# Rework of the vector engine's order of work, the final layer norm and the output stores in a fused ViT block (embedding, attention, expert layer)

A Trainium2 kernel in raw Bass, reviewed for correctness before it was run.

## The reference

~~~python
import numpy as np
import jax
import jax.numpy as jnp
def _softmax(x, axis=-1):
    return jax.nn.softmax(x, axis=axis)
def _gelu(x):
    return jax.nn.gelu(x, approximate=True)
def _silu(x):
    return jax.nn.silu(x)
def _sigmoid(x):
    return jax.nn.sigmoid(x)
def _layernorm(x, axis=-1, eps=1e-05):
    m = jnp.mean(x, axis=axis, keepdims=True)
    v = jnp.var(x, axis=axis, keepdims=True)
    return (x - m) / jnp.sqrt(v + eps)
def _scatter_add(tgt, idx, src, axis=0):
    return tgt.at[idx].add(src)
def _segment_sum(src, seg, n):
    return jax.ops.segment_sum(src, seg, n)
kernel_name = 'mk_vit_tower_postln_d1_tok_img768_r4_e30c38'
def setup_inputs(seed: int=0):
    np.random.seed(seed)
    _w = jnp.asarray
    def _rec_inputs():
        import jax
        import jax.numpy as jnp
        _rk = jax.random.key(seed)
        x = -0.00016672 + 0.999947 * jax.random.normal(jax.random.fold_in(_rk, 1), (16, 3, 96, 96), jnp.float32)
        return x
    x = _rec_inputs()
    def _L0_tok_setup():
        import jax, jax.numpy as jnp
        import numpy as np
        IMAGE_SIZE = 96
        PATCH = 16
        EMBED = 192
        NUM_PATCHES = (IMAGE_SIZE // PATCH) ** 2
        PATCH_DIM = PATCH * PATCH * 3
        def _patchify(x, patch):
            b, c, h, w = x.shape
            nh, nw = (h // patch, w // patch)
            x = x.reshape(b, c, nh, patch, nw, patch)
            x = x.transpose(0, 2, 4, 1, 3, 5)
            return x.reshape(b, nh * nw, c * patch * patch)
        key = jax.random.key(seed)
        k1, k2, k3, k4, k5 = jax.random.split(key, 5)
        x = jax.random.normal(k1, (64, 3, IMAGE_SIZE, IMAGE_SIZE), dtype=jnp.float32)
        W_emb = jax.random.normal(k2, (PATCH_DIM, EMBED), dtype=jnp.float32) * 0.02
        b_emb = jnp.zeros((EMBED,), dtype=jnp.float32)
        pos_embedding = jax.random.normal(k3, (1, NUM_PATCHES + 1, EMBED), dtype=jnp.float32) * 0.02
        cls_token = jax.random.normal(k4, (1, 1, EMBED), dtype=jnp.float32) * 0.02
        return {'x': x, 'W_emb': W_emb, 'b_emb': b_emb, 'pos_embedding': pos_embedding, 'cls_token': cls_token}
    _L0_tok_all = _L0_tok_setup()
    _L0_tok_in = {k: v for k, v in _L0_tok_all.items() if k in ('W_emb', 'b_emb', 'pos_embedding', 'cls_token')}
    del _L0_tok_all
    def _L0_attn_setup():
        import jax, jax.numpy as jnp
        import numpy as np
        D_IN = 192
        N_HEADS = 12
        HEAD_DIM = 192 // N_HEADS
        B, S = (4, 512)
        key = jax.random.key(seed)
        ks = jax.random.split(key, 10)
        sc = 0.02
        x = jax.random.normal(ks[0], (B, S, D_IN), dtype=jnp.float32)
        Wq = jax.random.normal(ks[1], (N_HEADS, D_IN, HEAD_DIM), dtype=jnp.float32) * sc
        Wk = jax.random.normal(ks[2], (N_HEADS, D_IN, HEAD_DIM), dtype=jnp.float32) * sc
        Wv = jax.random.normal(ks[3], (N_HEADS, D_IN, HEAD_DIM), dtype=jnp.float32) * sc
        bq = jax.random.normal(ks[4], (N_HEADS, HEAD_DIM), dtype=jnp.float32) * sc
        bk = jax.random.normal(ks[5], (N_HEADS, HEAD_DIM), dtype=jnp.float32) * sc
        bv = jax.random.normal(ks[6], (N_HEADS, HEAD_DIM), dtype=jnp.float32) * sc
        Wo = jax.random.normal(ks[7], (N_HEADS * HEAD_DIM, N_HEADS * HEAD_DIM), dtype=jnp.float32) * sc
        bo = jax.random.normal(ks[8], (N_HEADS * HEAD_DIM,), dtype=jnp.float32) * sc
        return {'x': x, 'Wq': Wq, 'Wk': Wk, 'Wv': Wv, 'bq': bq, 'bk': bk, 'bv': bv, 'Wo': Wo, 'bo': bo}
    _L0_attn_all = _L0_attn_setup()
    _L0_attn_in = {k: v for k, v in _L0_attn_all.items() if k in ('Wq', 'Wk', 'Wv', 'bq', 'bk', 'bv', 'Wo', 'bo')}
    del _L0_attn_all
    def _L0_ffn_setup():
        import jax, jax.numpy as jnp
        import numpy as np
        ALPHA = 1.702
        LIMIT = 7.0
        TOP_K = 2
        B, S, H, E, I = (2, 256, 192, 8, 192)
        key = jax.random.key(seed)
        ks = jax.random.split(key, 7)
        scale = 0.02
        return {'hidden_states': jax.random.normal(ks[0], (B, S, H), dtype=jnp.float32), 'Wr': jax.random.normal(ks[1], (H, E), dtype=jnp.float32) * scale, 'br': jax.random.normal(ks[2], (E,), dtype=jnp.float32) * scale, 'Wgu': jax.random.normal(ks[3], (E, H, 2 * I), dtype=jnp.float32) * scale, 'bgu': jax.random.normal(ks[4], (E, 2 * I), dtype=jnp.float32) * scale, 'Wd': jax.random.normal(ks[5], (E, I, H), dtype=jnp.float32) * scale, 'bd': jax.random.normal(ks[6], (E, H), dtype=jnp.float32) * scale}
    _L0_ffn_all = _L0_ffn_setup()
    _L0_ffn_in = {k: v for k, v in _L0_ffn_all.items() if k in ('Wr', 'br', 'Wgu', 'bgu', 'Wd', 'bd')}
    del _L0_ffn_all
    return {'x': x, 'L0_tok_W_emb': _L0_tok_in['W_emb'], 'L0_tok_b_emb': _L0_tok_in['b_emb'], 'L0_tok_pos_embedding': _L0_tok_in['pos_embedding'], 'L0_tok_cls_token': _L0_tok_in['cls_token'], 'L0_attn_Wq': _L0_attn_in['Wq'], 'L0_attn_Wk': _L0_attn_in['Wk'], 'L0_attn_Wv': _L0_attn_in['Wv'], 'L0_attn_bq': _L0_attn_in['bq'], 'L0_attn_bk': _L0_attn_in['bk'], 'L0_attn_bv': _L0_attn_in['bv'], 'L0_attn_Wo': _L0_attn_in['Wo'], 'L0_attn_bo': _L0_attn_in['bo'], 'L0_ffn_Wr': _L0_ffn_in['Wr'], 'L0_ffn_br': _L0_ffn_in['br'], 'L0_ffn_Wgu': _L0_ffn_in['Wgu'], 'L0_ffn_bgu': _L0_ffn_in['bgu'], 'L0_ffn_Wd': _L0_ffn_in['Wd'], 'L0_ffn_bd': _L0_ffn_in['bd']}
def reference(x, L0_tok_W_emb, L0_tok_b_emb, L0_tok_pos_embedding, L0_tok_cls_token, L0_attn_Wq, L0_attn_Wk, L0_attn_Wv, L0_attn_bq, L0_attn_bk, L0_attn_bv, L0_attn_Wo, L0_attn_bo, L0_ffn_Wr, L0_ffn_br, L0_ffn_Wgu, L0_ffn_bgu, L0_ffn_Wd, L0_ffn_bd):
    import jax
    import jax.numpy as jnp
    def _L0_tok_ref(x, W_emb, b_emb, pos_embedding, cls_token):
        import jax, jax.numpy as jnp
        import numpy as np
        IMAGE_SIZE = 96
        PATCH = 16
        EMBED = 192
        NUM_PATCHES = (IMAGE_SIZE // PATCH) ** 2
        PATCH_DIM = PATCH * PATCH * 3
        def _patchify(x, patch):
            b, c, h, w = x.shape
            nh, nw = (h // patch, w // patch)
            x = x.reshape(b, c, nh, patch, nw, patch)
            x = x.transpose(0, 2, 4, 1, 3, 5)
            return x.reshape(b, nh * nw, c * patch * patch)
        b = x.shape[0]
        patches = _patchify(x, PATCH)
        tok = jnp.einsum('bnd,de->bne', patches, W_emb) + b_emb
        cls = jnp.broadcast_to(cls_token, (b, 1, EMBED))
        tok = jnp.concatenate([cls, tok], axis=1)
        return tok + pos_embedding[:, :tok.shape[1], :]
    def _L0_attn_ref(x, Wq, Wk, Wv, bq, bk, bv, Wo, bo):
        import jax, jax.numpy as jnp
        import numpy as np
        D_IN = 192
        N_HEADS = 12
        HEAD_DIM = 192 // N_HEADS
        B, S = (4, 512)
        b, n, _ = x.shape
        q = jnp.einsum('bnd,hdk->bhnk', x, Wq) + bq[None, :, None, :]
        k = jnp.einsum('bnd,hdk->bhnk', x, Wk) + bk[None, :, None, :]
        v = jnp.einsum('bnd,hdk->bhnk', x, Wv) + bv[None, :, None, :]
        scores = jnp.einsum('bhqk,bhsk->bhqs', q, k)
        causal = jnp.tril(jnp.ones((n, n), dtype=bool))
        scores = jnp.where(causal[None, None, :, :], scores, -jnp.inf)
        scale = 1.0 / jnp.sqrt(jnp.asarray(HEAD_DIM, dtype=scores.dtype))
        weights = jax.nn.softmax(scores * scale, axis=-1)
        ctx = jnp.einsum('bhqs,bhsk->bhqk', weights, v)
        ctx = ctx.transpose(0, 2, 1, 3).reshape(b, n, N_HEADS * HEAD_DIM)
        return ctx @ Wo + bo
    def _L0_ffn_ref(hidden_states, Wr, br, Wgu, bgu, Wd, bd):
        import jax, jax.numpy as jnp
        import numpy as np
        ALPHA = 1.702
        LIMIT = 7.0
        TOP_K = 2
        B, S, H, E, I = (2, 256, 192, 8, 192)
        logits = jnp.einsum('bsh,he->bse', hidden_states, Wr) + br
        topk_vals, topk_idx = jax.lax.top_k(logits, TOP_K)
        router_scores = jax.nn.softmax(topk_vals, axis=-1)
        gu = jnp.einsum('bsh,ehf->bsef', hidden_states, Wgu) + bgu
        gu = jnp.minimum(gu, LIMIT)
        gate = gu[..., :I]
        up = jnp.maximum(gu[..., I:], -LIMIT)
        glu = gate * jax.nn.sigmoid(gate * ALPHA)
        activated = (up + 1.0) * glu
        down = jnp.einsum('bsei,eih->bseh', activated, Wd) + bd
        sel = jnp.take_along_axis(down, topk_idx[..., None], axis=2)
        output = jnp.sum(sel * router_scores[..., None], axis=2)
        return output
    h = _L0_tok_ref(x, L0_tok_W_emb, L0_tok_b_emb, L0_tok_pos_embedding, L0_tok_cls_token)
    h = _layernorm(h + _L0_attn_ref(h, L0_attn_Wq, L0_attn_Wk, L0_attn_Wv, L0_attn_bq, L0_attn_bk, L0_attn_bv, L0_attn_Wo, L0_attn_bo), axis=-1)
    h = _layernorm(h + _L0_ffn_ref(h, L0_ffn_Wr, L0_ffn_br, L0_ffn_Wgu, L0_ffn_bgu, L0_ffn_Wd, L0_ffn_bd), axis=-1)
    return h
_drawn_inputs = setup_inputs
def setup_inputs(seed=0):
    import zlib
    import numpy as np
    out = dict(_drawn_inputs(seed))
    spreads = {'L0_tok_b_emb': (0.0, 0.1)}
    factors = {'L0_attn_Wq': 8.0,
     'L0_attn_Wk': 8.0,
     'L0_attn_bq': 64.0,
     'L0_attn_bk': 64.0,
     'L0_ffn_br': 8.0,
     'L0_ffn_bgu': 24.173,
     'L0_ffn_bd': 3.964}
    for name, (base, spread) in spreads.items():
        noise = np.random.default_rng([zlib.crc32(name.encode()), seed]).standard_normal(out[name].shape)
        drawn = base * np.exp(spread * noise) if base else spread * noise
        out[name] = jnp.asarray(drawn.astype(out[name].dtype))
    for name, factor in factors.items():
        out[name] = (out[name] * factor).astype(out[name].dtype)
    return out
~~~

## The kernel before

This version passed the check below.

Parts that the change does not touch are left out, as marked.

~~~python
from contextlib import ExitStack
import concourse.bass as bass
from concourse import mybir
F32 = mybir.dt.float32
F32R = mybir.dt.float32r
BF16 = mybir.dt.bfloat16
U32 = mybir.dt.uint32
ALU = mybir.AluOpType
ACT = mybir.ActivationFunctionType
AX_X = mybir.AxisListType.X
P = 128
IMAGES, SEQ, D = 16, 37, 192
TOKENS = IMAGES * SEQ
HALF = TOKENS // 2
DB = D - P
PATCH_DIM = 768
CHUNKS = PATCH_DIM // P
HEADS, HD = 12, 16
PAIRS, MEMBERS = IMAGES // 2, 2
QG = 3
QH = HEADS // QG
VG = 4
VH = HEADS // VG
VW = 64
PAIR_TOKENS = MEMBERS * SEQ
SCORES = HEADS * SEQ
KEYS = VH * SEQ
EXPERTS, INNER = 8, 192
FT = EXPERTS * INNER // P
TILES = 5
PADDED = TILES * P
LAST = TOKENS - (TILES - 1) * P
PARTS = [(0, 2), (2, 5)]
X_RING = 4
LOTS = 6
TL = FT // LOTS
LOT_GU = TL * P
LOT = 4 * LOT_GU + TL * D
PIECES = 2 * LOTS
PIECE = LOT // 2
STAGES = 4
ATT_SCALE = 0.25
ALPHA, LIMIT, EPS = 1.702, 7.0, 1e-5
MASKED = -1e37
_COLS = [("pos_a", SEQ), ("pos_b", SEQ), ("bemb_a", 1), ("bemb_b", 1), ("cls_a", 1), ("cls_b", 1),
# ... lines 46 to 48 left out
COL = {}
# ... lines 50 to 53 left out
SMALL = _at
# ... lines 55 to 57 left out
def build_program(nc, x_t, w_emb, small, w_qk, w_v, w_o, sel, w_experts, out):
    with ExitStack() as ctx:
        def sb(stack, name, shape, dt=F32):
            return stack.enter_context(nc.sbuf_tensor(name, shape, dt))
        def sem(name):
            return ctx.enter_context(nc.semaphore(name))
# ... lines 64 to 110 left out
        with ExitStack() as att:
# ... lines 112 to 117 left out
            with ExitStack() as proj:
# ... lines 119 to 121 left out
                h_alo = sb(proj, "h_alo", [P, TOKENS], F32R)
                h_bst = sb(proj, "h_bst", [P, TOKENS], F32R)
                all_keys = sb(proj, "all_keys", [P, 2, PAIRS, SEQ])
            shifted = sb(att, "shifted", [PAIR_TOKENS, 2, SCORES])
            expd = sb(att, "expd", [PAIR_TOKENS, 2, SCORES])
            probs = sb(att, "probs", [PAIR_TOKENS, 2, SCORES])
            probs_t = sb(att, "probs_t", [KEYS, 2, VG, PAIR_TOKENS])
            top_score = sb(att, "top_score", [PAIR_TOKENS, 2, HEADS])
            prob_sum = sb(att, "prob_sum", [PAIR_TOKENS, 2, HEADS])
            prob_inv = sb(att, "prob_inv", [PAIR_TOKENS, 2, HEADS])
            NMAX = part_range(1)[1]
            GU_RING, RING = 5, 5
            gate = sb(att, "gate", [P, GU_RING, NMAX])
            up = sb(att, "up", [P, GU_RING, NMAX])
        sig = sb(ctx, "sig", [P, RING, NMAX])
        spread = sb(ctx, "spread", [P, RING, NMAX])
        sig_w = sb(ctx, "sig_w", [P, RING, NMAX])
        glu = sb(ctx, "glu", [P, RING, NMAX])
        hid = sb(ctx, "hid", [P, RING, NMAX])
        hid_hi = sb(ctx, "hid_hi", [P, RING, NMAX], F32R)
        hid_lo = sb(ctx, "hid_lo", [P, RING, NMAX], F32R)
        y2 = sb(ctx, "y2", [P, TILES, D])
        result = sb(ctx, "result", [P, TILES, D])
        bank = [ctx.enter_context(nc.psum_tensor(f"bank{i}", [P, 512], F32)) for i in range(8)]
        x_in = [sem(f"x_in{c}") for c in range(CHUNKS)]
        we_first_in, we_in, small_in, wqk_in, wv_in, wo_in, sel_in = (
            sem(n) for n in ("we_first_in", "we_in", "small_in", "wqk_in", "wv_in", "wo_in", "sel_in"))
        stage_in = [sem(f"stage_in{i}") for i in range(PIECES)]
        out_done = [sem(f"out_done{i}") for i in range(TILES)]
        warm_done = sem("warm_done")
        zeros_done = sem("zeros_done")
        zero_fill = sem("zero_fill")
        pool_zero = sem("pool_zero")
        prep_done = sem("prep_done")
        x_hi_done, x_lo_done = sem("x_hi_done"), sem("x_lo_done")
        we_hi_done, we_lo_done = sem("we_hi_done"), sem("we_lo_done")
        emb_chunk, emb_done = sem("emb_chunk"), sem("emb_done")
        res_done, h_hi_done, h_lo_done = sem("res_done"), sem("h_hi_done"), sem("h_lo_done")
        wqk_hi_done, wqk_lo_done = sem("wqk_hi_done"), sem("wqk_lo_done")
        qk_ps, q_done, k_done, all_keys_done = (sem(n) for n in ("qk_ps", "q_done", "k_done", "all_keys_done"))
        rep_done, v_ps, v_done = sem("rep_done"), sem("v_ps"), sem("v_done")
        scores_ps, top_done, shift_done, exp_done = (
            sem(n) for n in ("scores_ps", "top_done", "shift_done", "exp_done"))
        sum_done, inv_done, probs_done = sem("sum_done"), sem("inv_done"), sem("probs_done")
        probs_ps, probs_t_done, ctx_ps, ctx_done = (
            sem(n) for n in ("probs_ps", "probs_t_done", "ctx_ps", "ctx_done"))
        y_ps, stats_done, mv_done, std_done, rstd_done, h1_done = (
            sem(n) for n in ("y_ps", "stats_done", "mv_done", "std_done", "rstd_done", "h1_done"))
# ... lines 170 to 174 left out
        split_hi, split_done = sem("split_hi"), sem("split_done")
        wv_hi_done, wv_lo_done, sel_done = sem("wv_hi_done"), sem("wv_lo_done"), sem("sel_done")
        spread_ps, gate_ps, up_ps = sem("spread_ps"), sem("gate_ps"), sem("up_ps")
        spread_done, gate_done, up_done, sig_done = (
            sem(n) for n in ("spread_done", "gate_done", "up_done", "sig_done"))
        sigw_done, glu_done, hid_done = sem("sigw_done"), sem("glu_done"), sem("hid_done")
        hid_hi_done, hid_lo_done, down_ps = sem("hid_hi_done"), sem("hid_lo_done"), sem("down_ps")
        y2_done, stats2_done, mv2_done, std2_done, rstd2_done, result_done = (
            sem(n) for n in ("y2_done", "stats2_done", "mv2_done", "std2_done", "rstd2_done", "result_done"))
        def col(name, rows=P):
            a, b = COL[name]
            return sm[0:rows, a:b]
        units = [(part, t) for part in range(2) for t in range(FT)]
        UNITS = len(units)
        SPREAD = (2, 3, (8, 13))
        HIDDEN = (4, 4, (9, 14, 18))
        LO = (5, 5, (10, 15, 19))
        DOWN = (6, 6, (11, 16, 20))
        def due(u, step):
            lag, first, sooner = step
            def upto(v):
                return min(UNITS, v + 1 - lag + sum(v >= c for c in sooner)) if v >= first else 0
            return range(upto(u - 1), upto(u))
        GLU_ON_DVE = 2
        LAST_STEP = UNITS + DOWN[0] - len(DOWN[2])
        FIRST_PART_DOWN = next(u for u in range(LAST_STEP) if FT - 1 in due(u, DOWN))
        def tiles_down(u):
            return sum(PARTS[part][1] - PARTS[part][0] for part, _ in units[:u + 1])
        def acc(i):
            rows = LAST if i == TILES - 1 else P
            j = i % 2
            return bank[DOWN_BANK[i // 2]][0:rows, j * D:(j + 1) * D]
        def expert_weights(t, half):
            at = (t % TL) * P
            return [slice((2 * r + half) * LOT_GU + at, (2 * r + half) * LOT_GU + at + P) for r in range(2)]
        def down_weights(t):
            at = 4 * LOT_GU + (t % TL) * D
            return slice(at, at + D)
        QK_BANK = (5, 6, 7, 4, 0, 1)
        SCORES_BANK, VALUES_BANK, PROBS_BANK, CTX_BANK = (6, 7), (4, 2), 5, 3
        Y_BANK = (0, 1, 7, 5, 3)
        H1T_BANK = ((2, 0), (5, 7))
        ROUTER_BANK = (4, 5)
        GATE_BANK, UP_BANK, SPREAD_BANK = (0, 2), (1, 6), 3
        DOWN_BANK = (4, 5, 7)
        WARM_UP = 9
        POSITIONS = 16
        PREP = 21
# ... lines 223 to 226 left out
        def by_pair(t):
            return t.rearrange("d (p m k) -> d p m k", p=PAIRS // 2, m=MEMBERS)
        block = ctx.enter_context(nc.Block())
        @block.sync
        def _(sp):
            sp.dma_start(we_raw[:, 0, :], w_emb[:, 0, :]).then_inc(we_first_in, 16)
            for c in range(CHUNKS):
                sp.dma_start(x_raw[:, c, :], x_t[:, c, :]).then_inc(x_in[c], 16)
                if c == 0:
                    sp.dma_start(we_raw[:, 1:, :], w_emb[:, 1:, :]).then_inc(we_in, 16)
            sp.dma_start(wqk_raw[:], w_qk).then_inc(wqk_in, 16)
            sp.dma_start(sm[:], small).then_inc(small_in, 16)
            sp.dma_start(wv_raw[:], w_v).then_inc(wv_in, 16)
            sp.dma_start(sel_raw[:], sel).then_inc(sel_in, 16)
            for k in range(PIECES):
                if k >= STAGES:
                    sp.wait_ge(split_done, k - STAGES + 1)
                sp.dma_start(stage[:, k % STAGES, :], w_experts[:, k // 2, k % 2 * PIECE:(k % 2 + 1) * PIECE])\
                    .then_inc(stage_in[k], 16)
                if k == STAGES - 1:
                    sp.dma_start(wo_sb[:], w_o).then_inc(wo_in, 16)
            for i in range(TILES):
                rows = LAST if i == TILES - 1 else P
                sp.wait_ge(result_done, i + 1)
                sp.dma_start(out[i * P:i * P + rows, :], result[0:rows, i, :]).then_inc(out_done[i], 16)
            for i in range(TILES):
                sp.wait_ge(out_done[i], 16)
        @block.gpsimd
        def _(pool):
            pool.memset(wqk_hi[:].bitcast(F32), 0.0).then_inc(pool_zero, 1)
            for c in range(CHUNKS):
                pool.wait_ge(we_first_in if c == 0 else we_in, 16)
                pool.tensor_scalar(we_hi[:, c, :], we_raw[:, c, :], 1.0, 1.0, ALU.mult, ALU.mult)\
                    .then_inc(we_hi_done, 1)
                pool.wait_ge(we_hi_done, c + 1)
                pool.tensor_tensor(we_lo[:, c, :], we_raw[:, c, :], we_hi[:, c, :].bitcast(F32),
                                   ALU.subtract).then_inc(we_lo_done, 1)
            pool.wait_ge(wqk_in, 16)
            pool.wait_ge(pool_zero, 1)
            pool.wait_ge(zero_fill, 1)
            for w in range(2):
                for r in range(2):
# ... lines 269 to 272 left out
                    pool.tensor_tensor(wqk_lo[:, w, r, :, DB:2 * DB], src, dst.bitcast(F32),
                                       ALU.subtract).then_inc(wqk_lo_done, 1)
            pool.memset(queries[:], 0.0).then_inc(pool_zero, 1)
            needs = ((2, 0), (2, 2), (4, 4))
# ... lines 277 to 284 left out
            pool.tensor_scalar(sel_sb[:], sel_raw[:], 1.0, 1.0, ALU.mult, ALU.mult).then_inc(sel_done, 1)
            pool.memset(ctx_t[:, :, TOKENS:PADDED], 0.0).then_inc(pool_zero, 1)
            pool.wait_ge(emb_done, 4)
            pool.wait_ge(wqk_lo_done, 4)
            pool.wait_ge(wv_lo_done, 1)
            pool.wait_ge(sel_done, 1)
            def split_lo(k):
                lot, cols = k // 2, slice(k % 2 * PIECE, (k % 2 + 1) * PIECE)
                pool.wait_ge(split_hi, k + 1)
                pool.tensor_tensor(experts_lo[:, lot, cols], stage[:, k % STAGES, :],
                                   experts_hi[:, lot, cols].bitcast(F32), ALU.subtract).then_inc(split_done, 1)
            split_lo(0)
            split_lo(1)
            for p in range(PAIRS):
                pool.wait_ge(exp_done, p + 1)
                pool.wait_ge(inv_done, p + 1)
                if p >= 2:
                    pool.wait_ge(probs_ps, p - 1)
                pool.tensor_tensor(
                    probs[:, p % 2, :].rearrange("q (h k) -> q h k", h=HEADS),
# ... lines 305 to 328 left out
        def _(act):
            def deviations(*tiles):
                for i in tiles:
                    act.wait_ge(mv_done, i + 1)
                    act.activation(std[:, i:i + 1], mv[:, i, 1:2], ACT.Sqrt, bias=eps[:]).then_inc(std_done, 1)
            def h1_rounded(part):
                c0 = PARTS[part][0] * P
# ... lines 336 to 360 left out
            act.wait_ge(wv_in, 16)
            act.activation(wv_hi[:], wv_raw[:], ACT.Copy).then_inc(wv_hi_done, 1)
            for n in range(4):
                half, res, dst = n % 2, (res_a, res_b)[n // 2], (h_ahi[:], h_bst[0:DB, :])[n // 2]
# ... lines 365 to 367 left out
            def split_hi_piece(k):
                lot, cols = k // 2, slice(k % 2 * PIECE, (k % 2 + 1) * PIECE)
                act.wait_ge(stage_in[k], 16)
                act.activation(experts_hi[:, lot, cols], stage[:, k % STAGES, :], ACT.Copy).then_inc(split_hi, 1)
            act.wait_ge(emb_done, 4)
            split_hi_piece(0)
# ... lines 374 to 382 left out
                src = qk_bank(g, 0)
                for m in range(MEMBERS):
                    rows = slice(m * DB, (m + 1) * DB)
                    act.activation(queries[rows, g, :, m * SEQ:(m + 1) * SEQ], src[rows], ACT.Identity,
                                   bias=sm[rows, COL["bq"][0] + g:COL["bq"][0] + g + 1]).then_inc(q_done, 1)
            for p in range(PAIRS + 3):
                if p < PAIRS:
                    act.wait_ge(shift_done, p + 1)
                    if p >= 2:
                        act.wait_ge(probs_done, p - 1)
                    act.activation(expd[:, p % 2, :], shifted[:, p % 2, :], ACT.Exp, scale=ATT_SCALE)\
                        .then_inc(exp_done, 1)
                if 2 <= p < PAIRS + 2:
                    q = p - 2
                    act.wait_ge(probs_ps, q + 1)
                    if q >= 2:
                        act.wait_ge(ctx_ps, q - 1)
                    act.activation(probs_t[:, q % 2].rearrange("k g q -> k (g q)"),
                                   bank[PROBS_BANK][0:KEYS, 0:VG * PAIR_TOKENS], ACT.Copy)\
                        .then_inc(probs_t_done, 1)
                if p >= 3:
                    q = p - 3
                    act.wait_ge(ctx_ps, q + 1)
                    for c in range(2):
                        act.activation(ctx_t[:, c, q * PAIR_TOKENS:(q + 1) * PAIR_TOKENS],
                                       bank[CTX_BANK][:, c * PAIR_TOKENS:(c + 1) * PAIR_TOKENS], ACT.Identity,
                                       bias=sm[:, COL["bv"][0] + c:COL["bv"][0] + c + 1]).then_inc(ctx_done, 1)
                if p < PAIRS - 1:
                    split_hi_piece(p + 2)
                if p == PAIRS - 1:
                    deviations(0)
                if p == PAIRS:
                    deviations(1)
# ... lines 416 to 419 left out
            def hidden_hi(u):
# ... lines 421 to 423 left out
                if u >= RING:
                    act.wait_ge(down_ps, tiles_down(u - RING))
                act.activation(hid_hi[:, r, 0:n], hid[:, r, 0:n], ACT.Copy).then_inc(hid_hi_done, 1)
            for u in range(LAST_STEP):
# ... lines 428 to 441 left out
                    route_rounded(0)
                    h1_rounded(1)
                if u == 11:
                    route_rounded(1)
                for v in due(u, SPREAD):
                    n = part_range(units[v][0])[1]
                    act.wait_ge(spread_ps, v + 1)
                    if v >= RING:
                        act.wait_ge(sigw_done, v - RING + 1)
                    act.activation(spread[:, v % RING, 0:n], bank[SPREAD_BANK][:, 0:n], ACT.Copy)\
                        .then_inc(spread_done, 1)
                for v in due(u, HIDDEN):
                    if v == UNITS - 1:
                        act.wait_ge(mv2_done, 2)
                        act.activation(std[:, 0:2], mv[:, 0:2, 1], ACT.Sqrt, bias=eps[:]).then_inc(std2_done, 1)
                    hidden_hi(v)
                if u == 8:
                    shares(1)
            act.wait_ge(mv2_done, TILES)
            act.activation(std[:, 2:TILES], mv[:, 2:TILES, 1], ACT.Sqrt, bias=eps[:]).then_inc(std2_done, 1)
        @block.vector
        def _(dve):
            dve.memset(zeros_bf[:], 0.0).then_inc(zeros_done, 1)
            dve.memset(eps[:], EPS).then_inc(prep_done, 1)
            dve.memset(route_st[:].bitcast(F32), 0.0).then_inc(prep_done, 1)
            dve.memset(res_a[:, TOKENS:PADDED], 0.0).then_inc(prep_done, 1)
            dve.memset(res_b[:, TOKENS:PADDED], 0.0).then_inc(prep_done, 1)
            for e in range(EXPERTS):
                dve.memset(expert_ids[:, e:e + 1], float(e)).then_inc(prep_done, 1)
            dve.memset(wqk_lo[:].bitcast(F32), 0.0).then_inc(zero_fill, 1)
            for c in range(CHUNKS):
                dve.wait_ge(x_hi_done, c + 1)
                if c >= X_RING:
                    dve.wait_ge(emb_chunk, c - X_RING + 1)
                dve.tensor_tensor(x_lo[:, c % X_RING, :], x_raw[:, c, :], x_hi[:, c % X_RING, :].bitcast(F32),
                                  ALU.subtract).then_inc(x_lo_done, 1)
            dve.wait_ge(wv_hi_done, 1)
            dve.tensor_tensor(wv_lo[:], wv_raw[:], wv_hi[:].bitcast(F32), ALU.subtract)\
                .then_inc(wv_lo_done, 1)
            dve.wait_ge(small_in, 16)
            for part, rows in (("a", P), ("b", DB)):
                pos, bias, cls = (col(f"{n}_{part}", rows) for n in ("pos", "bemb", "cls"))
                dve.tensor_scalar(pos[:, 1:SEQ], pos[:, 1:SEQ], bias, None, ALU.add).then_inc(prep_done, 1)
                dve.tensor_scalar(pos[:, 0:1], pos[:, 0:1], cls, None, ALU.add).then_inc(prep_done, 1)
            dve.wait_ge(prep_done, POSITIONS)
            def embedded(n):
                half, res, rows, part = n % 2, (res_a, res_b)[n // 2], (P, DB)[n // 2], "ab"[n // 2]
                dve.wait_ge(emb_done, n + 1)
                dve.tensor_tensor(
                    res[:, half * HALF:(half + 1) * HALF].rearrange("d (b k) -> d b k", k=SEQ),
                    bank[n][0:rows, 0:HALF].rearrange("d (b k) -> d b k", k=SEQ),
                    col(f"pos_{part}", rows).unsqueeze(1).broadcast_to([rows, IMAGES // 2, SEQ]),
                    ALU.add).then_inc(res_done, 1)
            def rests(n):
                half, res = n % 2, (res_a, res_b)[n // 2]
                hi, lo = ((h_ahi[:], h_alo[:]), (h_bst[0:DB, :], h_bst[DB:P, :]))[n // 2]
                dve.wait_ge(res_done, n + 1)
                dve.wait_ge(h_hi_done, n + 1)
                dve.tensor_tensor(slots(lo, half), by_pair(res[:, half * HALF:(half + 1) * HALF]),
                                  slots(hi.bitcast(F32), half), ALU.subtract).then_inc(h_lo_done, 1)
            for n in range(5):
                if n < 4:
# ... lines 504 to 506 left out
            dve.memset(values[:, :, :, :, VH * HD:VW], 0.0).then_inc(zero_fill, 1)
            dve.tensor_copy(ident_bf[:], col("ident")).then_inc(prep_done, 1)
            dve.tensor_copy(causal_bf[:], col("causal")).then_inc(prep_done, 1)
            dve.tensor_scalar(bu1[:], col("bu"), 1.0, None, ALU.add).then_inc(prep_done, 1)
            wr = sm[:, COL["wr_a"][0]:COL["wr_b"][1]]
            dve.tensor_copy(wr_hi[:], wr).then_inc(prep_done, 1)
            dve.tensor_copy(bd_hi[:], col("bd", 40)).then_inc(prep_done, 1)
            dve.wait_ge(prep_done, PREP)
            dve.tensor_tensor(wr_lo[:], wr, wr_hi[:].bitcast(F32), ALU.subtract).then_inc(prep_done, 1)
            dve.tensor_tensor(bd_lo[:], col("bd", 40), bd_hi[:].bitcast(F32), ALU.subtract)\
                .then_inc(prep_done, 1)
# ... lines 518 to 535 left out
            def pair_step(p):
# ... lines 537 to 545 left out
                if p < PAIRS:
# ... lines 547 to 549 left out
                    dve.tensor_tensor(by_head(shifted[:, p % 2, :]), src,
                                      top_score[:, p % 2, :].unsqueeze(2).broadcast_to([PAIR_TOKENS, HEADS, SEQ]),
                                      ALU.subtract).then_inc(shift_done, 1)
                if p >= 1:
                    dve.wait_ge(sum_done, q + 1)
                    if q >= 2:
                        dve.wait_ge(probs_done, q - 1)
                    dve.reciprocal(prob_inv[:, q % 2, :], prob_sum[:, q % 2, :]).then_inc(inv_done, 1)
            def norm_stats(i):
                dve.wait_ge(y_ps, i + 1)
                dve.bn_stats(stats[:, i, :], bank[Y_BANK[i]][:, 0:D]).then_inc(stats_done, 1)
                dve.wait_ge(stats_done, i + 1)
                dve.bn_aggr(mv[:, i, :], stats[:, i, :]).then_inc(mv_done, 1)
            def norm_apply(i):
                dve.wait_ge(std_done, i + 1)
                dve.reciprocal(rstd[:, i:i + 1], std[:, i:i + 1]).then_inc(rstd_done, 1)
                dve.wait_ge(rstd_done, i + 1)
                dve.wait_ge(mv_done, i + 1)
                dve.tensor_scalar(h1[:, i, :], bank[Y_BANK[i]][:, 0:D], mv[:, i, 0:1], rstd[:, i:i + 1],
                                  ALU.subtract, ALU.mult).then_inc(h1_done, 1)
            def h1_rests(part):
                c0 = PARTS[part][0] * P
                n = (PARTS[part][1] - PARTS[part][0]) * P
                bank_a, bank_b = H1T_BANK[part]
                dve.wait_ge(h1_hi_done, 2 * part + 1)
                dve.tensor_tensor(h1_alo[:, c0:c0 + n], bank[bank_a][:, 0:n],
                                  h1_ahi[:, c0:c0 + n].bitcast(F32), ALU.subtract).then_inc(h1_lo_done, 1)
                dve.wait_ge(h1_hi_done, 2 * part + 2)
                dve.tensor_tensor(h1_bst[DB:P, c0:c0 + n], bank[bank_b][0:DB, 0:n],
                                  h1_bst[0:DB, c0:c0 + n].bitcast(F32), ALU.subtract).then_inc(h1_lo_done, 1)
            for p in range(PAIRS + 1):
                if p == 0:
                    value_rows(0)
                pair_step(p)
                if 1 <= p < PAIRS:
                    value_rows(p)
                if p == 6:
                    norm_stats(0)
            norm_stats(1)
            norm_apply(0)
            norm_apply(1)
            def choose(part, steps=range(5)):
                a, b = PARTS[part]
                n = b - a
                for step in steps:
                    if step == 0:
                        dve.wait_ge(logit_ps, part + 1)
                        dve.tensor_tensor(
                            logits[:, a:b, :],
                            bank[ROUTER_BANK[part]][:, 0:n * EXPERTS].rearrange("t (i e) -> t i e", e=EXPERTS),
                            col("br").unsqueeze(1).broadcast_to([P, n, EXPERTS]), ALU.add).then_inc(router, 1)
                    if step == 1:
                        dve.wait_ge(router, 5 * part + 1)
# ... lines 603 to 641 left out
            def gates(u):
# ... lines 643 to 654 left out
                dve.tensor_scalar(up[:, r, 0:n], bank[UP_BANK[u % 2]][:, 0:n], bu1[:, t:t + 1], LIMIT + 1.0,
                                  ALU.add, ALU.min).then_inc(up_done, 1)
            def hidden(u):
                n = part_range(units[u][0])[1]
                r = u % RING
                if u >= UNITS - GLU_ON_DVE:
                    dve.wait_ge(sigw_done, u + 1)
                    dve.wait_ge(hid_done, u - RING + 1)
# ... lines 663 to 667 left out
                    dve.wait_ge(hid_hi_done, u - RING + 1)
                    dve.wait_ge(hid_lo_done, u - RING + 1)
                dve.scalar_tensor_tensor(out=hid[:, r, 0:n], in0=up[:, u % GU_RING, 0:n], scalar=1.0 - LIMIT,
                                         in1=glu[:, r, 0:n], op0=ALU.max, op1=ALU.mult).then_inc(hid_done, 1)
            def hidden_lo(u):
                n = part_range(units[u][0])[1]
                r = u % RING
                dve.wait_ge(hid_hi_done, u + 1)
                if u >= RING:
                    dve.wait_ge(down_ps, tiles_down(u - RING))
                dve.tensor_tensor(hid_lo[:, r, 0:n], hid[:, r, 0:n], hid_hi[:, r, 0:n].bitcast(F32),
                                  ALU.subtract).then_inc(hid_lo_done, 1)
            def sum_stats(*tiles):
                for i in tiles:
                    rows = LAST if i == TILES - 1 else P
                    dve.wait_ge(down_ps, tiles_down(FT - 1) if i < 2 else tiles_down(UNITS - 1) - (i < 4))
                    dve.tensor_tensor(y2[0:rows, i, :], acc(i), h1[0:rows, i, :], ALU.add).then_inc(y2_done, 1)
                for i in tiles:
                    rows = LAST if i == TILES - 1 else P
                    dve.wait_ge(y2_done, i + 1)
                    dve.bn_stats(stats[0:rows, i, :], y2[0:rows, i, :]).then_inc(stats2_done, 1)
                for i in tiles:
                    rows = LAST if i == TILES - 1 else P
                    dve.wait_ge(stats2_done, i + 1)
                    dve.bn_aggr(mv[0:rows, i, :], stats[0:rows, i, :]).then_inc(mv2_done, 1)
            def results(lot, a, b):
                dve.wait_ge(std2_done, lot + 1)
                dve.reciprocal(rstd[:, a:b], std[:, a:b]).then_inc(rstd2_done, 1)
                dve.wait_ge(rstd2_done, lot + 1)
                for i in range(a, b):
                    rows = LAST if i == TILES - 1 else P
                    dve.tensor_scalar(result[0:rows, i, :], y2[0:rows, i, :], mv[0:rows, i, 0:1],
                                      rstd[0:rows, i:i + 1], ALU.subtract, ALU.mult).then_inc(result_done, 1)
            h1_rests(0)
            norm_stats(2)
            norm_stats(3)
            norm_apply(2)
            norm_stats(4)
            norm_apply(3)
            norm_apply(4)
            for u in range(LAST_STEP):
                if u < UNITS:
                    gates(u)
                if u == 0:
                    choose(0)
                if u == 1:
                    share_out(0)
                if u == 2:
                    route_rests(0)
                if u == 3:
                    h1_rests(1)
                if u in (7, 8, 9):
                    choose(1, [(0, 2, 4)[u - 7]])
                for v in due(u, HIDDEN):
                    hidden(v)
                for v in due(u, LO):
                    hidden_lo(v)
                if u in (7, 8):
                    choose(1, [(1, 3)[u - 7]])
                if u == 9:
                    share_out(1)
                if u == 11:
                    route_rests(1)
                if u == FIRST_PART_DOWN + 1:
                    sum_stats(0)
                if u == FIRST_PART_DOWN + 2:
                    sum_stats(1)
            results(0, 0, 2)
            sum_stats(2, 3, 4)
            dve.wait_ge(mv2_done, TILES)
            results(1, 2, TILES)
        @block.tensor
        def _(pe):
            pe.wait_ge(zeros_done, 1)
            for _ in range(WARM_UP):
                pe.matmul(bank[7][:, :], zeros_bf[:, 0:P], zeros_bf[:], start=True, stop=True)
            outs = [(0, 0, P, 0), (1, 0, P, 1), (2, P, D, 0), (3, P, D, 1)]
            for c in range(CHUNKS - 2):
                pe.wait_ge(we_lo_done, c + 1)
                terms = ((we_hi, x_hi, x_hi_done), (we_lo, x_hi, x_hi_done), (we_hi, x_lo, x_lo_done))
                for k, (w, x, ready) in enumerate(terms):
                    pe.wait_ge(ready, c + 1)
                    for b, d0, d1, half in outs:
                        mm = pe.matmul(bank[b][0:d1 - d0, 0:HALF], w[:, c, d0:d1],
                                       x[:, c % X_RING, half * HALF:(half + 1) * HALF],
                                       start=(c == 0 and k == 0), stop=False)
                mm.then_inc(emb_chunk, 1)
            pe.wait_ge(we_lo_done, CHUNKS)
# ... lines 756 to 764 left out
            A_HI, A_LO, B_ALL = ((wqk_hi, 0, h_ahi), (wqk_lo, 0, h_ahi)), ((wqk_hi, 0, h_alo),), \
# ... lines 766 to 777 left out
            EARLY = 4
# ... lines 779 to 808 left out
            def pair_values(p):
                if p == 0:
                    pe.wait_ge(rep_done, 3)
                    pe.wait_ge(wv_lo_done, 1)
                    pe.wait_ge(q_done, 2 * QG - 2)
                if p >= 2:
# ... lines 815 to 823 left out
            def turn(p):
                pe.wait_ge(probs_done, p + 1)
                if p >= 1:
                    pe.wait_ge(probs_t_done, p)
                for g in range(VG):
                    mm = pe.transpose(bank[PROBS_BANK][0:KEYS, g * PAIR_TOKENS:(g + 1) * PAIR_TOKENS],
                                      probs[:, p % 2, g * KEYS:(g + 1) * KEYS],
                                      sm[0:PAIR_TOKENS, COL["ident"][0]:COL["ident"][0] + PAIR_TOKENS])
                mm.then_inc(probs_ps, 1)
            def contexts(p):
                pe.wait_ge(probs_t_done, p + 1)
                pe.wait_ge(v_done, p + 1)
                if p >= 1:
                    pe.wait_ge(ctx_done, 2 * p)
                for m in range(MEMBERS):
                    for g in range(VG):
                        r0, c0 = VW * (g % 2), (g // 2) * PAIR_TOKENS + m * SEQ
                        mm = pe.matmul(bank[CTX_BANK][r0:r0 + VW, c0:c0 + SEQ], values[:, m, p, g, :],
                                       probs_t[:, p % 2, g, m * SEQ:(m + 1) * SEQ], start=True, stop=True)
                mm.then_inc(ctx_ps, 1)
            ident = col("ident")
            def project(i):
# ... lines 846 to 850 left out
                pe.matmul(y[:, P:D], res_b[:, cols], ident[0:DB, 0:DB], start=False, stop=True)\
                    .then_inc(y_ps, 1)
            def turn_h1(part):
                a, b = PARTS[part]
                pe.wait_ge(h1_done, b)
                for r, (c0, c1) in enumerate(((0, P), (P, D))):
# ... lines 857 to 859 left out
                    mm.then_inc(h1t_ps, 1)
            def router_logits(part, tiles):
                a, b = PARTS[part]
                pe.wait_ge(h1_hi_done, 2 * part + 2)
# ... lines 864 to 876 left out
            def gate_up(u):
# ... lines 878 to 882 left out
                if part == 0 and t % TL == 0:
                    pe.wait_ge(split_done, 2 * lot + 2)
                for which, done, used in ((0, gate_ps, gate_done), (1, up_ps, up_done)):
                    if u >= 2:
# ... lines 887 to 901 left out
            def spreads(u):
# ... lines 903 to 908 left out
                pe.matmul(bank[SPREAD_BANK][:, 0:n], sel_sb[:, t * P:(t + 1) * P], route_st[:, t0:t0 + n],
                          start=True, stop=True).then_inc(spread_ps, 1)
            def down(u):
                part, t = units[u]
# ... lines 913 to 920 left out
                for i in range(a, b):
                    rows = LAST if i == TILES - 1 else P
                    cols = slice((i - a) * P, (i - a) * P + rows)
                    for k, (h, wt) in enumerate(((hid_hi, experts_hi), (hid_lo, experts_hi),
                                                 (hid_hi, experts_lo))):
                        mm = pe.matmul(acc(i), h[:, u % RING, cols], wt[:, t // TL, down_weights(t)],
                                       start=False, stop=(t == FT - 1 and k == 2), skip_group_check=True)
                    mm.then_inc(down_ps, 1)
            pair_values(0)
            for p in range(PAIRS + 3):
# ... lines 931 to 936 left out
                if p == PAIRS + 2:
                    turn_h1(0)
                    pe.wait_ge(ctx_done, 2 * 6)
                    pe.wait_ge(shift_done, PAIRS)
                    project(2)
                if p >= 3:
                    contexts(p - 3)
                if p == 5:
                    pe.wait_ge(wo_in, 16)
                    pe.wait_ge(ctx_done, 2 * 2)
                    project(0)
                if p == 7:
                    pe.wait_ge(ctx_done, 2 * 4)
                    project(1)
            pe.wait_ge(ctx_done, 2 * 7)
            project(3)
            pe.wait_ge(ctx_done, 2 * PAIRS)
            project(4)
            pe.wait_ge(sel_done, 1)
            for u in range(LAST_STEP):
                if u < UNITS:
                    gate_up(u)
                if u == 0:
                    router_logits(0, (0, 1))
                if u == 2:
                    routes(0)
                    turn_h1(1)
                for v in due(u, SPREAD)[:1]:
                    spreads(v)
                if u in (4, 5, 6):
                    router_logits(1, (u - 2,))
                for v in due(u, DOWN):
                    down(v)
                for v in due(u, SPREAD)[1:]:
                    spreads(v)
                if u == 10:
                    routes(1)
_OUTS = [((TOKENS, D), "float32")]
def kernel(**inputs):
# ... lines 976 to 1047 left out
    for name, a in (("x_t", x_t), ("w_emb", w_emb), ("small", small), ("w_qk", w_qk), ("w_v", w_v),
                    ("w_o", wo), ("sel", sel), ("w_experts", w_experts)):
        arrays[name] = np.ascontiguousarray(a)
        args.append(nc.dram_tensor(name, a.shape, mybir.dt.from_np(a.dtype), kind="ExternalInput").ap())
    args.append(nc.dram_tensor("out_0", (TOKENS, D), F32, kind="ExternalOutput").ap())
# ... lines 1053 to 1056 left out
~~~

## The change

The change shortens the tail and balances the engines. The vector engine takes one probability evacuation and one context evacuation from the scalar engine at the end of attention. The second-part residual is added in PSUM by an identity matmul of `h1`, so the last layer norm of tiles 2 to 4 reads the accumulators directly and `y2` shrinks to two tiles. Five output stores become three, and the spread, router and standard-deviation steps are moved to smooth the expert pipeline.

~~~diff
--- before.py
+++ after.py
@@ -139,16 +139,16 @@
         glu = sb(ctx, "glu", [P, RING, NMAX])
         hid = sb(ctx, "hid", [P, RING, NMAX])
         hid_hi = sb(ctx, "hid_hi", [P, RING, NMAX], F32R)
         hid_lo = sb(ctx, "hid_lo", [P, RING, NMAX], F32R)
-        y2 = sb(ctx, "y2", [P, TILES, D])
+        y2 = sb(ctx, "y2", [P, 2, D])
         result = sb(ctx, "result", [P, TILES, D])
         bank = [ctx.enter_context(nc.psum_tensor(f"bank{i}", [P, 512], F32)) for i in range(8)]
         x_in = [sem(f"x_in{c}") for c in range(CHUNKS)]
         we_first_in, we_in, small_in, wqk_in, wv_in, wo_in, sel_in = (
             sem(n) for n in ("we_first_in", "we_in", "small_in", "wqk_in", "wv_in", "wo_in", "sel_in"))
         stage_in = [sem(f"stage_in{i}") for i in range(PIECES)]
-        out_done = [sem(f"out_done{i}") for i in range(TILES)]
+        out_done = [sem(f"out_done{i}") for i in range(3)]
         warm_done = sem("warm_done")
         zeros_done = sem("zeros_done")
         zero_fill = sem("zero_fill")
         pool_zero = sem("pool_zero")
@@ -185,9 +185,9 @@
             a, b = COL[name]
             return sm[0:rows, a:b]
         units = [(part, t) for part in range(2) for t in range(FT)]
         UNITS = len(units)
-        SPREAD = (2, 3, (8, 13))
+        SPREAD = (3, 3, (5, 8, 13))
         HIDDEN = (4, 4, (9, 14, 18))
         LO = (5, 5, (10, 15, 19))
         DOWN = (6, 6, (11, 16, 20))
         def due(u, step):
@@ -244,14 +244,19 @@
                 sp.dma_start(stage[:, k % STAGES, :], w_experts[:, k // 2, k % 2 * PIECE:(k % 2 + 1) * PIECE])\
                     .then_inc(stage_in[k], 16)
                 if k == STAGES - 1:
                     sp.dma_start(wo_sb[:], w_o).then_inc(wo_in, 16)
-            for i in range(TILES):
-                rows = LAST if i == TILES - 1 else P
-                sp.wait_ge(result_done, i + 1)
-                sp.dma_start(out[i * P:i * P + rows, :], result[0:rows, i, :]).then_inc(out_done[i], 16)
-            for i in range(TILES):
-                sp.wait_ge(out_done[i], 16)
+            def store(n, a, b):
+                sp.dma_start(out[a * P:b * P, :].rearrange("(i t) d -> t i d", t=P), result[:, a:b, :])\
+                    .then_inc(out_done[n], 16)
+            sp.wait_ge(result_done, 2)
+            store(0, 0, 2)
+            sp.wait_ge(result_done, 3)
+            sp.dma_start(out[(TILES - 1) * P:TOKENS, :], result[0:LAST, TILES - 1, :]).then_inc(out_done[1], 16)
+            sp.wait_ge(result_done, 5)
+            store(2, 2, 4)
+            for n in range(3):
+                sp.wait_ge(out_done[n], 16)
         @block.gpsimd
         def _(pool):
             pool.memset(wqk_hi[:].bitcast(F32), 0.0).then_inc(pool_zero, 1)
             for c in range(CHUNKS):
@@ -391,17 +396,17 @@
                     if p >= 2:
                         act.wait_ge(probs_done, p - 1)
                     act.activation(expd[:, p % 2, :], shifted[:, p % 2, :], ACT.Exp, scale=ATT_SCALE)\
                         .then_inc(exp_done, 1)
-                if 2 <= p < PAIRS + 2:
+                if 2 <= p < PAIRS + 2 and p != PAIRS:
                     q = p - 2
                     act.wait_ge(probs_ps, q + 1)
                     if q >= 2:
                         act.wait_ge(ctx_ps, q - 1)
                     act.activation(probs_t[:, q % 2].rearrange("k g q -> k (g q)"),
                                    bank[PROBS_BANK][0:KEYS, 0:VG * PAIR_TOKENS], ACT.Copy)\
                         .then_inc(probs_t_done, 1)
-                if p >= 3:
+                if p >= 3 and p != PAIRS:
                     q = p - 3
                     act.wait_ge(ctx_ps, q + 1)
                     for c in range(2):
                         act.activation(ctx_t[:, c, q * PAIR_TOKENS:(q + 1) * PAIR_TOKENS],
@@ -450,9 +455,9 @@
                         act.wait_ge(sigw_done, v - RING + 1)
                     act.activation(spread[:, v % RING, 0:n], bank[SPREAD_BANK][:, 0:n], ACT.Copy)\
                         .then_inc(spread_done, 1)
                 for v in due(u, HIDDEN):
-                    if v == UNITS - 1:
+                    if v == UNITS - 2:
                         act.wait_ge(mv2_done, 2)
                         act.activation(std[:, 0:2], mv[:, 0:2, 1], ACT.Sqrt, bias=eps[:]).then_inc(std2_done, 1)
                     hidden_hi(v)
                 if u == 8:
@@ -474,16 +479,16 @@
                 if c >= X_RING:
                     dve.wait_ge(emb_chunk, c - X_RING + 1)
                 dve.tensor_tensor(x_lo[:, c % X_RING, :], x_raw[:, c, :], x_hi[:, c % X_RING, :].bitcast(F32),
                                   ALU.subtract).then_inc(x_lo_done, 1)
-            dve.wait_ge(wv_hi_done, 1)
-            dve.tensor_tensor(wv_lo[:], wv_raw[:], wv_hi[:].bitcast(F32), ALU.subtract)\
-                .then_inc(wv_lo_done, 1)
             dve.wait_ge(small_in, 16)
             for part, rows in (("a", P), ("b", DB)):
                 pos, bias, cls = (col(f"{n}_{part}", rows) for n in ("pos", "bemb", "cls"))
                 dve.tensor_scalar(pos[:, 1:SEQ], pos[:, 1:SEQ], bias, None, ALU.add).then_inc(prep_done, 1)
                 dve.tensor_scalar(pos[:, 0:1], pos[:, 0:1], cls, None, ALU.add).then_inc(prep_done, 1)
+            dve.wait_ge(wv_hi_done, 1)
+            dve.tensor_tensor(wv_lo[:], wv_raw[:], wv_hi[:].bitcast(F32), ALU.subtract)\
+                .then_inc(wv_lo_done, 1)
             dve.wait_ge(prep_done, POSITIONS)
             def embedded(n):
                 half, res, rows, part = n % 2, (res_a, res_b)[n // 2], (P, DB)[n // 2], "ab"[n // 2]
                 dve.wait_ge(emb_done, n + 1)
@@ -584,8 +589,20 @@
                 if 1 <= p < PAIRS:
                     value_rows(p)
                 if p == 6:
                     norm_stats(0)
+            q = PAIRS - 2
+            dve.wait_ge(probs_ps, q + 1)
+            dve.wait_ge(probs_t_done, q)
+            dve.wait_ge(ctx_ps, q - 1)
+            dve.tensor_copy(probs_t[:, q % 2].rearrange("k g q -> k (g q)"),
+                            bank[PROBS_BANK][0:KEYS, 0:VG * PAIR_TOKENS]).then_inc(probs_t_done, 1)
+            q = PAIRS - 3
+            dve.wait_ge(ctx_ps, q + 1)
+            dve.tensor_tensor(ctx_t[:, :, q * PAIR_TOKENS:(q + 1) * PAIR_TOKENS],
+                              bank[CTX_BANK][:, 0:2 * PAIR_TOKENS].rearrange("d (c q) -> d c q", c=2),
+                              col("bv").unsqueeze(2).broadcast_to([P, 2, PAIR_TOKENS]), ALU.add)\
+                .then_inc(ctx_done, 2)
             norm_stats(1)
             norm_apply(0)
             norm_apply(1)
             def choose(part, steps=range(5)):
@@ -676,36 +693,34 @@
                 if u >= RING:
                     dve.wait_ge(down_ps, tiles_down(u - RING))
                 dve.tensor_tensor(hid_lo[:, r, 0:n], hid[:, r, 0:n], hid_hi[:, r, 0:n].bitcast(F32),
                                   ALU.subtract).then_inc(hid_lo_done, 1)
+            def sum_h1(i):
+                dve.wait_ge(down_ps, tiles_down(FT - 1))
+                dve.tensor_tensor(y2[:, i, :], acc(i), h1[:, i, :], ALU.add).then_inc(y2_done, 1)
+            def before_norm(i):
+                return y2[:, i, :] if i < 2 else acc(i)
             def sum_stats(*tiles):
                 for i in tiles:
                     rows = LAST if i == TILES - 1 else P
-                    dve.wait_ge(down_ps, tiles_down(FT - 1) if i < 2 else tiles_down(UNITS - 1) - (i < 4))
-                    dve.tensor_tensor(y2[0:rows, i, :], acc(i), h1[0:rows, i, :], ALU.add).then_inc(y2_done, 1)
-                for i in tiles:
+                    if i < 2:
+                        dve.wait_ge(y2_done, i + 1)
+                    else:
+                        dve.wait_ge(down_ps, tiles_down(UNITS - 1) - (i < 4))
+                    dve.bn_stats(stats[0:rows, i, :], before_norm(i)).then_inc(stats2_done, 1)
+                for n, i in enumerate(tiles):
                     rows = LAST if i == TILES - 1 else P
-                    dve.wait_ge(y2_done, i + 1)
-                    dve.bn_stats(stats[0:rows, i, :], y2[0:rows, i, :]).then_inc(stats2_done, 1)
-                for i in tiles:
-                    rows = LAST if i == TILES - 1 else P
-                    dve.wait_ge(stats2_done, i + 1)
+                    dve.wait_ge(stats2_done, tiles[0] + n + 1)
                     dve.bn_aggr(mv[0:rows, i, :], stats[0:rows, i, :]).then_inc(mv2_done, 1)
-            def results(lot, a, b):
+            def results(lot, tiles):
+                a, b = PARTS[lot]
                 dve.wait_ge(std2_done, lot + 1)
                 dve.reciprocal(rstd[:, a:b], std[:, a:b]).then_inc(rstd2_done, 1)
                 dve.wait_ge(rstd2_done, lot + 1)
-                for i in range(a, b):
+                for i in tiles:
                     rows = LAST if i == TILES - 1 else P
-                    dve.tensor_scalar(result[0:rows, i, :], y2[0:rows, i, :], mv[0:rows, i, 0:1],
+                    dve.tensor_scalar(result[0:rows, i, :], before_norm(i), mv[0:rows, i, 0:1],
                                       rstd[0:rows, i:i + 1], ALU.subtract, ALU.mult).then_inc(result_done, 1)
-            h1_rests(0)
-            norm_stats(2)
-            norm_stats(3)
-            norm_apply(2)
-            norm_stats(4)
-            norm_apply(3)
-            norm_apply(4)
             for u in range(LAST_STEP):
                 if u < UNITS:
                     gates(u)
                 if u == 0:
@@ -728,15 +743,16 @@
                     share_out(1)
                 if u == 11:
                     route_rests(1)
                 if u == FIRST_PART_DOWN + 1:
-                    sum_stats(0)
+                    sum_h1(0)
+                    sum_h1(1)
                 if u == FIRST_PART_DOWN + 2:
-                    sum_stats(1)
-            results(0, 0, 2)
+                    sum_stats(0, 1)
+            results(0, (0, 1))
             sum_stats(2, 3, 4)
             dve.wait_ge(mv2_done, TILES)
-            results(1, 2, TILES)
+            results(1, (4, 2, 3))
         @block.tensor
         def _(pe):
             pe.wait_ge(zeros_done, 1)
             for _ in range(WARM_UP):
@@ -955,13 +971,18 @@
             pe.wait_ge(sel_done, 1)
             for u in range(LAST_STEP):
                 if u < UNITS:
                     gate_up(u)
+                if u == UNITS:
+                    for i in range(*PARTS[1]):
+                        rows = LAST if i == TILES - 1 else P
+                        pe.matmul(acc(i), ident[:, 0:rows], h1[:, i, :], start=False, stop=False,
+                                  skip_group_check=True)
                 if u == 0:
                     router_logits(0, (0, 1))
                 if u == 2:
+                    turn_h1(1)
                     routes(0)
-                    turn_h1(1)
                 for v in due(u, SPREAD)[:1]:
                     spreads(v)
                 if u in (4, 5, 6):
                     router_logits(1, (u - 2,))
~~~

## The check

The check is the build for the chip, then a run in the instruction-level simulator with its race detector on. The run must end, and the outputs must be finite and agree with the reference within bounds. The ways it can end:

A. it passes
B. a data race: two accesses to the same memory (SBUF, PSUM or DRAM) that nothing orders, a PSUM bank conflict among them
C. a semaphore race: a wait that different increments can meet, or an increment or clear that is not ordered with a wait and can change what the wait sees
D. deadlock or hang: instructions wait on each other for ever, whether the build finds the cycle, the simulator stops, or the run times out
E. NaN or inf turns up in an output or on the way
F. wrong values: finite, but they differ from the reference by more than the check allows
G. a read of memory that was never written or still holds another tile's data, or an access out of bounds
H. the build refuses the kernel: no space, an operand or instruction that the hardware rules do not allow, or a check of the builder such as low-precision accumulation
I. the chip stops the program with an error

## The review, before the run

**Vector program between attention and the expert loop (least trust).** The diff deletes seven calls just before `for u in range(LAST_STEP):`. They are `h1_rests(0)`, `norm_stats(2)`, `norm_stats(3)`, `norm_apply(2)`, `norm_stats(4)`, `norm_apply(3)` and `norm_apply(4)`. No added line puts them back. The hunk offsets (+17 before this hunk, +15 after it, +16 at the tensor hunk) leave no room for a hidden re-insertion. The left-out lines are unchanged, and the earlier version made these calls here.

Counts after the change:
- `h1_done` is incremented only in `norm_apply`. Calls remain for tiles 0 and 1, so it ends at 2. `turn_h1(1)` executes `pe.wait_ge(h1_done, b)` with b = 5, which is never met.
- `mv_done` from `norm_stats` ends at 2 (tiles 0 and 1). Any `deviations` call for tiles 2 to 4 waits for 3, 4 and 5.
- `h1_lo_done` comes only from `h1_rests`. The part 0 call is gone. The part 1 call at u == 3 waits for `h1_hi_done` 3, which needs `h1_rounded(1)`, which needs the transposes in `turn_h1(1)`. It therefore stays at 0.

The tensor engine must wait on `h1_lo_done` before the low terms of the gate and router products. The exact wait is in left-out lines, but the earlier version could not have been race-free without it. It probably stops at `gate_up(0)` or `router_logits(0, ...)`, and at the latest in `turn_h1(1)` at u == 2. The vector engine then starves in `gates`, and sync waits for `result_done` for ever. Because the low-half wait never passes, unwritten `h1_alo` is not read first.

**Could something fail before that?**
- `probs_t_done`: ACT gives 1 to 6 for q = 0..5. DVE waits for 6 and adds the seventh. ACT's q = 7 waits for `probs_ps` 8, and `turn(7)` needs `probs_t_done` 7. Increments and waits are ordered.
- `probs_t` slot 0 for q = 6: DVE waits for `ctx_ps` 5, so `contexts(4)` has finished reading it. Safe.
- `ctx_done`: ACT gives 10 for q = 0..4. DVE waits for `ctx_ps` 6 and adds 2. `contexts(6)` and `project(2)` wait for 12. Safe. The increment of 2 on a compute instruction is unusual and leaves a small build risk.
- Banks 5 and 3: PE rewrites them only after `probs_t_done` 7 and `ctx_done` 12, so DVE's reads do not collide.
- No cycle at the end of attention: ACT's `deviations(1)` needs `norm_stats(1)`, which follows the two new DVE evacuations. Those need only `turn(6)` and `contexts(5)`, both possible by then.
- `wv_lo` later in the DVE order: it depends only on `small_in` and `wv_hi_done`. Safe.

**Later code, had it been reached.**
- `SPREAD` still leads `HIDDEN`: cumulative 4 against 2 at u = 5, 9 against 7 at u = 9, 15 against 13 at u = 14.
- `FIRST_PART_DOWN` is 16, so `sum_stats(0, 1)` runs at u = 18. ACT's wait for `mv2_done` 2 falls at u = 23. Safe.
- `stats2_done` waits are 1, 2 and then 3, 4, 5, matching issue order.
- Result order 0, 1, 4, 2, 3 matches the store waits 2, 3, 5. All 592 rows are stored.
- `y2` with two tiles is indexed only for i < 2.
- The identity matmul adds `h1` with `start=False`. Its tile 4 rows past 80 meet zeros of `ident`. However, `h1` tiles 2 to 4 now have no writer at all, for the same reason as above.

Chances: A 1%, B 1%, C 1%, D 92%, E 0.5%, F 0.5%, G 1%, H 2.5%, I 0.5%.
Forecast: D.

## The result

The version deadlocked.

~~~text
DeadlockException: Deadlock detected!
simulate(): machine quiescent with 31 timeline(s) still parked — deadlock:
  core 0 I-1791: parked on SemWait { wait: SyncWait { sync_type: semaphore, id: 170, ant_name: Some("h1_lo_done"), wait_mode: sem_ge_imm, wait_value: Some(2), wait_reg: None }, receive_overhead_ns: 12 }
  core 0 I-203: parked on SemWait { wait: SyncWait { sync_type: semaphore, id: 178, ant_name: Some("split_hi"), wait_mode: sem_ge_imm, wait_value: Some(11), wait_reg: None }, receive_overhead_ns: 35 }
  core 0 I-205: parked on DeviceAcquire { device: Engine { engine: Pool, component: WAIT_STAGE }, role: OTHER, parts: DeviceParts { mask: 65535, mode: 0 } }
  core 0 I-207: parked on DeviceAcquire { device: Engine { engine: Pool, component: WAIT_STAGE }, role: OTHER, parts: DeviceParts { mask: 65535, mode: 0 } }
  core 0 I-2415: parked on DeviceAcquire { device: Engine { engine: Activation, component: WAIT_STAGE }, role: OTHER, parts: DeviceParts { mask: 65535, mode: 0 } }
  core 0 I-495: parked on SemWait { wait: SyncWait { sync_type: semaphore, id: 164, ant_name: Some("mv_done"), wait_mode: sem_ge_imm, wait_value: Some(3), wait_reg: None }, receive_overhead_ns: 8 }
  core 0 I-497: parked on DeviceAcquire { device: Engine { engine: Activation, component: WAIT_STAGE }, role: OTHER, parts: DeviceParts { mask: 65535, mode: 0 } }
  core 0 I-499: parked on DeviceAcquire { device: Engine { engine: Activation, component: WAIT_STAGE }, role: OTHER, parts: DeviceParts { mask: 65535, mode: 0 } }
  core 0 I-501: parked on DeviceAcquire { device: Engine { engine: Activation, component: WAIT_STAGE }, role: OTHER, parts: DeviceParts { mask: 65535, mode: 0 } }
  core 0 I-503: parked on DeviceAcquire { device: Engine { engine: Activation, component: WAIT_STAGE }, role: OTHER, parts: DeviceParts { mask: 65535, mode: 0 } }
  core 0 I-505: parked on DeviceAcquire { device: Engine { engine: Activation, component: WAIT_STAGE }, role: OTHER, parts: DeviceParts { mask: 65535, mode: 0 } }
  core 0 I-506: parked on DeviceAcquire { device: Engine { engine: Activation, component: WAIT_STAGE }, role: OTHER, parts: DeviceParts { mask: 65535, mode: 0 } }
  core 0 I-508: parked on DeviceAcquire { device: Engine { engine: Activation, component: WAIT_STAGE }, role: OTHER, parts: DeviceParts { mask: 65535, mode: 0 } }
  core 0 I-516: parked on DeviceAcquire { device: Engine { engine: Activation, component: ISSUE_QUEUE }, role: OTHER, parts: DeviceParts { mask: 65535, mode: 0 } }
  core 0 I-86
~~~

## The repair

A later version passed the same check. Against the failing version:

~~~diff
--- before.py
+++ after.py
@@ -714,18 +714,25 @@
             def results(lot, tiles):
                 a, b = PARTS[lot]
                 dve.wait_ge(std2_done, lot + 1)
                 dve.reciprocal(rstd[:, a:b], std[:, a:b]).then_inc(rstd2_done, 1)
                 dve.wait_ge(rstd2_done, lot + 1)
                 for i in tiles:
                     rows = LAST if i == TILES - 1 else P
                     dve.tensor_scalar(result[0:rows, i, :], before_norm(i), mv[0:rows, i, 0:1],
                                       rstd[0:rows, i:i + 1], ALU.subtract, ALU.mult).then_inc(result_done, 1)
+            h1_rests(0)
+            norm_stats(2)
+            norm_stats(3)
+            norm_apply(2)
+            norm_stats(4)
+            norm_apply(3)
+            norm_apply(4)
             for u in range(LAST_STEP):
                 if u < UNITS:
                     gates(u)
                 if u == 0:
                     choose(0)
                 if u == 1:
                     share_out(0)
                 if u == 2:
                     route_rests(0)
~~~

## Why

**The fault.** The hunk that rewrites `sum_stats` and `results` also deletes seven calls on the vector engine. They stood between `results` and `for u in range(LAST_STEP):`: `h1_rests(0)`, `norm_stats(2)`, `norm_stats(3)`, `norm_apply(2)`, `norm_stats(4)`, `norm_apply(3)` and `norm_apply(4)`. The functions remain and so do their waiters on other engines, but nothing calls them for these tiles and this part.

**The counts that follow.**
- `mv_done`: `norm_stats(0)` at p == 6 and the later `norm_stats(1)` give 2.
- `h1_done`: `norm_apply(0)` and `norm_apply(1)` give 2. `turn_h1(1)` waits with b = 5.
- `h1_lo_done`: each `h1_rests` call adds 2. The only call left is `h1_rests(1)`, at u == 3 of the vector loop.

**The message `mv_done` 3.** `act.wait_ge(mv_done, i + 1)` in `deviations` reaches 3 for i = 2. The vector engine waits on the same semaphore in `norm_apply`, but no longer calls it for tile 2. The parked instruction is therefore the scalar engine's, and no remaining instruction raises `mv_done` past 2. This wait hangs without any cycle.

**The message `h1_lo_done` 2.** Among the printed lines, `h1_rests` alone raises this semaphore. Its calls stand in the vector program around `gates(0)`, in this order:
1. In the earlier version, `h1_rests(0)` came before the loop. It is now gone.
2. `gates(0)` comes at u == 0.
3. `h1_rests(1)` comes at u == 3, and it alone could bring the count to 2.

`h1_rests(1)` first waits for `h1_hi_done` 3, a part 1 half that `h1_rounded(1)` must produce. That needs the transposes of `turn_h1(1)`, whose `h1_done` 5 is unreachable. The late increments therefore cannot arrive. The waiter is most likely the tensor engine, about to read `h1_alo` and the low half of `h1_bst` for part 0. The exact wait lies in left-out lines.

**The message `split_hi` 11.** This matches `pool.wait_ge(split_hi, k + 1)` with k = 10. The scalar engine produces `split_hi`, and it is stuck at `mv_done` with further instructions queued. GpSimd's wait is thus most likely a consequence. The place of piece 10 in the scalar program is not printed.

**The repair.** It restores the same seven lines in the same place and changes nothing else.
- `norm_stats(2)` brings `mv_done` to 3, the scalar engine raises `std_done` to 3, and `norm_apply(2)` proceeds. Tiles 3 and 4 follow the same pattern.
- `mv_done` and `h1_done` reach 5. `h1_rests(0)` brings `h1_lo_done` to 2 before the loop.
- The restored lines also write `h1` tiles 2 to 4, `h1_alo` and the low half of `h1_bst` for part 0. The expert layer and the new identity matmul need that data.

This is a cure: missing work is done again, and no wait is weakened. All seven lines belong to it.

The rest of the original change stays as it was in the passing version. That covers the moved `probs_t` and `ctx_t` evacuations, the smaller `y2`, the three stores, the new `SPREAD` and the residual matmul. None of it caused the hang.

**Not settled.** The tool names no engine for I-1791 and its list is cut off. It is not shown whether the tensor engine stopped in `gate_up(0)` or `router_logits(0, (0, 1))`, nor where the vector and sync engines parked. Restoring only some of the seven lines was not run. By the counts, restoring only `h1_rests(0)` would leave `mv_done` at 2.

## On a chip

The same program should hang on a chip, because no instruction ever raises `mv_done` to 3; this rests on the code, and no chip run is shown. The Trainium skill's page "Debugging Trainium Hangs" lists an unsatisfiable set of semaphore waits among the causes of a hang, which would end in the runtime's execution timeout.

## The review in hindsight

The review was right on the letter and the cause. The deciding step was to list the seven deleted calls, confirm that no added line restores them, and recount. "`mv_done` from `norm_stats` ends at 2" and "Any `deviations` call for tiles 2 to 4 waits for 3, 4 and 5" predict the parked wait on `mv_done` 3 exactly. Its claim that the tensor engine must wait on `h1_lo_done` was an inference about left-out lines, and it agrees with the parked wait for 2. It also checked that the remaining `h1_rests(1)` cannot supply those increments, which a plain search for any producer would have missed.

There is one real gap. The review never traced GpSimd, whose `pool.wait_ge(split_hi, k + 1)` also parks, at 11, on work of the scalar engine. That does not affect the forecast. The suspicion it kept about `.then_inc(ctx_done, 2)` as a build risk was unfounded, since that line stands in the version that passed.

## What to carry to other kernels

When a change rewrites helper functions, compare the list of calls before and after as well as the bodies: a deleted call takes its semaphore increments and its written data with it. For every semaphore a deleted call raised, recount the final value and hold it against the largest wait on every engine, its own included. A later call that raises the same semaphore counts only if it can be reached, so place it in its engine's program order behind everything it waits for.
